# A change to a kernel

A Trainium2 kernel in raw Bass. Each change is traced through the code before it is run; then its result is given, and at the end why.

## The inputs

From the reference program:

~~~python
kernel_name = 'mk_gnn_resnorm_d4_gnn_r8_03eb74'
~~~

The reference program's inputs, by name, type and shape:

~~~text
x: float32 [1250, 1024]
src: int32 [21250]
dst: int32 [21250]
edge_type_8: int32 [21250]
L0_gnn_W: float32 [1024, 1024]
L0_gnn_b: float32 [1024]
L1_gnn_W_self0: float32 [1024, 1024]
L1_gnn_W_neigh0: float32 [1024, 1024]
L1_gnn_b0: float32 [1024]
L1_gnn_W_self1: float32 [1024, 1024]
L1_gnn_W_neigh1: float32 [1024, 1024]
L1_gnn_b1: float32 [1024]
L2_gnn_rms_w: float32 [1024]
L2_gnn_W_down: float32 [1024, 256]
L2_gnn_Wl: float32 [256, 256]
L2_gnn_Wr: float32 [256, 256]
L2_gnn_att: float32 [4, 64]
L2_gnn_W_up: float32 [256, 1024]
L3_gnn_weight: float32 [8, 1024, 1024]
L3_gnn_root: float32 [1024, 1024]
L3_gnn_bias: float32 [1024]
L3_gnn_w_gate: float32 [2048, 1024]
L3_gnn_b_gate: float32 [1024]
~~~

## The kernel

This version passes the check below. Parts that the changes do not touch are left out, as marked.

~~~python
from contextlib import ExitStack
import concourse.bass as bass
from concourse import mybir
F32 = mybir.dt.float32
F32R = mybir.dt.float32r
F16 = mybir.dt.float16
I32 = mybir.dt.int32
ALU = mybir.AluOpType
ACT = mybir.ActivationFunctionType
AX = mybir.AxisListType
N = 1250
D = 1024
NT = 10
EP = 125
# ... lines 15 to 20 stand in the diff
LN_EPS = 1e-5
RMS_EPS = 1e-6
NEG = -3.0e38
XS = 1024.0
KB = 1024
BASE = 16512
class Sem:
# ... lines 28 to 30 left out
class Queue:
    def __init__(self):
        self.items = []
        self.seen = {}
    def wait(self, tok):
        sem, v = tok
        if v > self.seen.get(sem, 0):
            self.seen[sem] = v
            self.items.append(lambda e: e.wait_ge(sem.h, v))
    def put(self, fn, deps, sem, k):
        last = {}
        for s, v in deps:
            last[s] = max(v, last.get(s, 0))
        for t in last.items():
            self.wait(t)
        if sem is None:
            self.items.append(fn)
            return None
        sem.n += k
        self.items.append(lambda e: fn(e).then_inc(sem.h, k))
        return (sem, sem.n)
    def run(self, e):
        for f in self.items:
            f(e)
def program(nc, x, src, dst, ety, w0, b0, ws0, wn0, bb0, ws1, wn1, bb1, rmsw, wdown, wl, wr, att, wup,
            wrel, root, bias, wgate, bgate, out):
    ctx = ExitStack()
    with ctx:
        def sem(name):
            return Sem(ctx.enter_context(nc.semaphore(name)))
        def at(name, shape, dt, kb):
            return nc.alloc_sbuf_tensor_at(name, shape, dt, offset=BASE + int(kb * KB))
        def dram(name, shape):
            return nc.dram_tensor(name, shape, F32, kind="Internal").ap()
        T0 = [dram(f"T0_{i}", (TPAD, N)) for i in range(3)]
        TR = dram("TR", (RPAD, N))
# ... lines 67 to 73 stand in the diff
        XR = dram("XR", (N, 256))
        PE, DV, AC, PL, SP = Queue(), Queue(), Queue(), Queue(), Queue()
        P, V, A, G = sem("P"), sem("V"), sem("A"), sem("G")
        dmas = []
        def dsem(name):
            s = sem(name)
            dmas.append(s)
            return s
        def pe(fn, *deps):
            return PE.put(fn, deps, P, 1)
        def dv(fn, *deps, chain=True):
            if chain:
                DV.wait((V, V.n))
            return DV.put(fn, deps, V, 1)
        def ac(fn, *deps):
            return AC.put(fn, deps, A, 1)
        def pl(fn, *deps):
            return PL.put(fn, deps, G, 1)
        def dma(q, s, o, i, *deps, scattered=False):
            return q.put(lambda e: e.dma_start(o, i, allow_slow_non_contiguous=scattered), deps, s, 16)
        def barrier(also=()):
            for q in (PE, DV, AC, SP):
                for s in (P, V, A, *bar_dmas, *also):
                    q.wait((s, s.n))
        banks = [ctx.enter_context(nc.psum_tensor(f"ps{i}", [128, 512], F32)) for i in range(8)]
        free = [[] for _ in range(8)]
        turn = [0]
        def bank(n=8):
            b = turn[0] % n
            turn[0] += 1
            return b, banks[b]
        def mm(b, ap, pairs, *deps):
            for t in (*free[b], *deps):
                PE.wait(t)
            n = len(pairs)
            for q, (l, r) in enumerate(pairs):
                f = (lambda e, l=l, r=r, q=q: e.matmul(ap, l, r, start=(q == 0), stop=(q == n - 1)))
                tok = PE.put(f, (), P if q == n - 1 else None, 1)
            return tok
        ident = at("ident", [128, 128], F32, 0)
# ... lines 114 to 116 left out
        bc = at("bc", [128, D], F32, 6)
# ... lines 118 to 126 left out
        onesr = at("onesr", [128, 2], F32R, 20.5625)
        deg = at("deg", [128, 10], F32, 20.625)
        dis = at("dis", [128, 10], F32, 20.6875)
        t10 = at("t10", [128, 2, 10], F32, 20.75)
        dinv = at("dinv", [128, 10], F32, 20.875)
        st = at("st", [128, 3, 2, 6], F32, 20.9375)
        mv = at("mv", [128, 3, 12], F32, 21.125)
# ... lines 134 to 142 stand in the diff
        g1 = pl(lambda e: e.memset(lmask[:, :], 1.0))
        pl(lambda e: e.affine_select(out=ident[:, :], in_=ident[:, :], compare_op=ALU.not_equal, fill=1.0, base=0,
                                     pattern=[[-1, 128]], channel_multiplier=1), g0)
        pl(lambda e: e.affine_select(out=lmask[:, :], in_=lmask[:, :], compare_op=ALU.is_gt, fill=0.0, base=0,
# ... lines 147 to 153 stand in the diff
            t_e = dma(SP, s_e, ei[:, n, :], a.rearrange("(p t) -> p t", t=ET))
        s_z0 = dsem("s_z0")
        for t in T0:
            t_z0 = dma(SP, s_z0, t.rearrange("(p a) (b f) -> p (a b) f", p=128, f=625),
                       zero[:, None, :].broadcast_to([128, 20, 625]), g_zero)
        s_w0 = dsem("s_w0")
        wnat = at("wnat", [128, 8, D], F32, O + 120)
        t_w0 = dma(SP, s_w0, wnat[:, :, :], w0.rearrange("(k p) n -> p k n", p=128))
        s_bc = dsem("s_bc")
# ... lines 163 to 168 stand in the diff
        dv(lambda e: e.scalar_tensor_tensor(out=key[:, 1, :], in0=ef[:, 2, :], scalar=float(N), in1=ef[:, 0, :],
                                            op0=ALU.mult, op1=ALU.add))
        t_key = dv(lambda e: e.scalar_tensor_tensor(out=key[:, 1, :], in0=key[:, 1, :], scalar=float(N),
                                                    in1=ef[:, 1, :], op0=ALU.mult, op1=ALU.add))
        t_adr = {}
        def dedupe(w, t0, n):
            for g in range(t0, t0 + n, 4):
                ts = list(range(g, min(g + 4, t0 + n)))
                b, ps = bank()
                for t in free[b]:
                    PE.wait(t)
                for m, t in enumerate(ts):
                    tok = mm(b, ps[0:EP, 125 * m:125 * m + 125],
                             [(key[:, w, t:t + 1].broadcast_to([EP, EP]), ident[0:EP, 0:EP])], t_key, g_const)
                for m, t in enumerate(ts):
                    pv = ps[0:EP, 125 * m:125 * m + 125]
                    dv(lambda e, pv=pv, t=t: e.tensor_scalar(
                        out=eqj[:, 0, :], in0=pv, scalar1=key[:, w, t:t + 1], scalar2=0.0, op0=ALU.is_equal,
                        op1=ALU.add, accum_out=cnt[:, w, t:t + 1]), tok)
                    last = dv(lambda e, pv=pv, t=t: e.scalar_tensor_tensor(
                        out=eqj[:, 1, :], in0=pv, scalar=key[:, w, t:t + 1], in1=lmask[0:EP, 0:125],
                        op0=ALU.is_equal, op1=ALU.mult, accum_out=dup[:, w, t:t + 1]))
# ... lines 191 to 207 left out
        s_t0 = [dsem(f"s_t0{i}") for i in range(3)]
# ... lines 209 to 216 left out
        s_xin = [dsem(f"s_xin{i}") for i in range(3)]
        s_xin_use = [[], [], []]
        bar_dmas = []
        def transpose_rows(i, tile, dst_t, deps, scale=None, use=None):
            r = ROWS[i]
            for h in range(2):
                b, ps = bank()
                for t in (*free[b], *deps):
                    PE.wait(t)
                for m in range(4):
                    k = 4 * h + m
                    f = (lambda e, k=k, m=m, ps=ps: e.transpose(
                        ps[:, 128 * m:128 * m + r], tile[0:r, 128 * k:128 * k + 128], ident[0:r, 0:r]))
                    tok = PE.put(f, (), P if m == 3 else None, 1)
                pv = ps[:, :].rearrange("p (m c) -> p m c", m=4)[:, :, 0:r]
                if scale is None:
                    free[b] = [ac(lambda e, pv=pv, h=h: e.activation(
                        dst_t[:, 4 * h:4 * h + 4, 128 * i:128 * i + r], pv, ACT.Copy), tok)]
                else:
                    for m in range(4):
                        k = 4 * h + m
                        free[b] = [ac(lambda e, pv=pv, k=k, m=m: e.mul(
                            dst_t[:, k, 128 * i:128 * i + r], pv[:, m, :], scale[:, k:k + 1]), tok)]
            return tok
        PE.wait(g_const)
# ... lines 242 to 245 left out
        for k in range(8):
            for h in range(2):
                b, ps = bank()
                for t in (*free[b], t_w0):
                    PE.wait(t)
# ... lines 251 to 258 left out
        for i in range(NT):
            r = ROWS[i]
            for j in range(2):
# ... lines 262 to 264 left out
                free[b] = [dv(lambda e, i=i, j=j, r=r, ps=ps: e.tensor_tensor(
                    yraw[0:r, i, 512 * j:512 * j + 512], ps[0:r, :], bc[0:r, 512 * j:512 * j + 512], ALU.add),
                    tok, t_b, chain=False)]
        for q in range(5):
            dedupe(1, 34 * q, 34)
        s_z1 = dsem("s_z1")
# ... lines 271 to 273 left out
        s_tr = dsem("s_tr")
        for t in range(ET):
            scatter(s_tr, TR, 1, t, RPAD * N - 1, t_z1, (s_tr, s_tr.n), t_adr[1, t])
        t_tr = (s_tr, s_tr.n)
        s_em = dsem("s_em")
# ... lines 279 to 281 left out
        bar_dmas = [s_w0, s_bc, *s_xin]
        barrier()
        bp = at("bp", [128, NT, N], F32R, O + 120)
        slab = [[at(f"slab{a}{i}", [128, N], F32, O + 5 * (3 * a + i)) for i in range(3)] for a in range(2)]
        s_sl = [[dsem(f"s_sl{a}{i}") for i in range(3)] for a in range(2)]
        used = [[], []]
        for i in range(NT):
            r, a = ROWS[i], i % 2
            toks = [dma(SP, s_sl[a][n], slab[a][n][0:r, :], T0[n][128 * i:128 * i + r, :], t_t0[n], *used[a])
                    for n in range(3)]
            dv(lambda e, a=a, r=r: e.tensor_tensor(slab[a][0][0:r, :], slab[a][0][0:r, :], slab[a][1][0:r, :], ALU.add),
               *toks)
            dv(lambda e, a=a, r=r: e.tensor_tensor(slab[a][0][0:r, :], slab[a][0][0:r, :], slab[a][2][0:r, :], ALU.add))
            dv(lambda e, a=a, r=r, i=i: e.tensor_tensor(
                slab[a][0][0:r, 128 * i:128 * i + r], slab[a][0][0:r, 128 * i:128 * i + r], ident[0:r, 0:r], ALU.add))
            used[a] = [dv(lambda e, a=a, r=r, i=i: e.tensor_copy(bp[0:r, i, :], slab[a][0][0:r, :]))]
        t_bp = used[1][0]
        def degrees(mat, dst, *deps):
            b, ps = bank()
            t0 = dv(lambda e: e.memset(dst[:, :], 1.0))
            for i in range(NT):
                tok = mm(b, ps[0:ROWS[i], 2 * i:2 * i + 2],
                         [(mat[0:ROWS[k], k, 128 * i:128 * i + ROWS[i]], onesr[0:ROWS[k], :]) for k in range(NT)], *deps)
            pv = ps[:, 0:20].rearrange("p (i c) -> p i c", c=2)
            dv(lambda e: e.tensor_copy(dst[:, 0:9], pv[:, 0:9, 0]), tok)
            free[b] = [dv(lambda e: e.tensor_copy(dst[0:98, 9:10], pv[0:98, 9:10, 0]), tok)]
        def rsqrt(y, v, t, deps=()):
            s = ac(lambda e: e.activation(y, v, ACT.Sqrt), (V, V.n), *deps)
            dv(lambda e: e.reciprocal(y, y), s)
            dv(lambda e: e.tensor_tensor(t, v, y, ALU.mult))
# ... lines 312 to 317 stand in the diff
        ylo = at("ylo", [128, NT, D], F32R, O + 80)
        yt = [at(f"yt{i}", [128, D], F32, O + 30 + 4 * i) for i in range(2)]
        for i in range(NT):
            r, a = ROWS[i], i % 2
            t0 = dv(lambda e, i=i, r=r, a=a: e.tensor_scalar(
                out=yt[a][0:r, :], in0=yraw[0:r, i, :], scalar1=dis[0:r, i:i + 1], scalar2=None, op0=ALU.mult))
            t1 = ac(lambda e, i=i, r=r, a=a: e.activation(yhi[0:r, i, :], yt[a][0:r, :], ACT.Copy), t0)
# ... lines 325 to 332 stand in the diff
            r = ROWS[i]
            for h in range(2):
                dv(lambda e, h=h: e.bn_stats(st[0:r, m, h, :], z[0:r, 512 * h:512 * h + 512]), *deps, chain=(h == 0))
            dv(lambda e: e.bn_aggr(mv[0:r, m, 0:2], st[0:r, m, :, :].rearrange("p a b -> p (a b)")))
            dv(lambda e: e.tensor_scalar(out=mv[0:r, m, 2:3], in0=mv[0:r, m, 1:2], scalar1=LN_EPS, scalar2=None,
                                         op0=ALU.add))
            rsqrt(mv[0:r, m, 3:4], mv[0:r, m, 2:3], mv[0:r, m, 4:5])
            return dv(lambda e: e.tensor_scalar(out=o[0:r, :], in0=z[0:r, :], scalar1=mv[0:r, m, 0:1],
                                                scalar2=mv[0:r, m, 3:4], op0=ALU.subtract, op1=ALU.mult))
        used = [[], []]
        for i in range(NT):
            r, a = ROWS[i], i % 2
            t_x = dma(SP, s_xr[a], xres[a][0:r, :], x[128 * i:128 * i + r, :], *used[a])
            for j in range(2):
                b, ps = bank()
                c = slice(512 * j, 512 * j + 512)
                tok = mm(b, ps[0:r, :], [(bp[0:ROWS[k], k, 128 * i:128 * i + r], y[0:ROWS[k], k, c])
                                         for k in range(NT) for y in (yhi, ylo)])
                free[b] = [dv(lambda e, i=i, r=r, a=a, c=c, ps=ps: e.scalar_tensor_tensor(
                    out=zt[a][0:r, c], in0=ps[0:r, :], scalar=dis[0:r, i:i + 1], in1=xres[a][0:r, c],
                    op0=ALU.mult, op1=ALU.add), tok, t_x, *used[a], chain=False)]
            t_n = layer_norm(i, zt[a], zt[a], a)
            t_o = dma(AC, s_xo[a], X1[128 * i:128 * i + r, :], zt[a][0:r, :], t_n)
            t_p = transpose_rows(i, zt[a], xT, [t_n])
            used[a] = [t_n, t_o, t_p]
        bar_dmas = [*s_xr, *s_xo]
        barrier()
        am = at("am", [128, NT, N], F32R, O + 40)
        for k in range(NT):
            rk = ROWS[k]
            for g in range(3):
                b, ps = bank()
                ds = list(range(4 * g, min(4 * g + 4, NT)))
                for t in free[b]:
                    PE.wait(t)
# ... lines 368 to 375 left out
        for k in range(NT):
            rk = ROWS[k]
# ... lines 378 to 383 left out
        barrier()
# ... lines 385 to 388 left out
        s_wb = [dsem(f"s_wb{i}") for i in range(3)]
        s_ho = [dsem(f"s_ho{i}") for i in range(4)]
# ... lines 391 to 398 left out
        def sage(ws, wn, bias_v, dest, relu):
            t_b = dma(SP, s_bc, bc[:, :], bias_v.rearrange("(a n) -> a n", a=1).broadcast_to([128, D]))
            for j in range(2):
                n1, t_n = load_w(wn, j)
                n2, t_s = load_w(ws, j)
                for i in range(NT):
# ... lines 405 to 408 left out
                    t1 = ac(lambda e, i=i, r=r, ps=ps: e.activation(hhi[0:r, i, :], ps[0:r, :], ACT.Copy), tok)
# ... lines 410 to 433 left out
        bar_dmas = [*s_wb, *s_ho, s_bc]
        sage(ws0, wn0, bb0, HD, True)
        barrier()
        lt = [at(f"lt{i}", [128, D], F32, O + 89 + 4 * i) for i in range(4)]
        s_lt = [dsem(f"s_lt{i}") for i in range(4)]
        used = [[], [], [], []]
        for i in range(NT):
            r, a = ROWS[i], i % 4
            t_l = dma(SP, s_lt[a], lt[a][0:r, :], HD[128 * i:128 * i + r, :], *used[a])
            used[a] = [transpose_rows(i, lt[a], xT, [t_l])]
        bar_dmas = [*s_lt]
        barrier()
        bar_dmas = [*s_wb, *s_ho, s_bc]
        sage(ws1, wn1, bb1, ZD, False)
        barrier()
# ... lines 449 to 452 left out
        s_zl = [dsem(f"s_zl{i}") for i in range(3)]
        s_x2 = [dsem(f"s_x2{i}") for i in range(3)]
        used = [[], [], []]
        for i in range(NT):
            r, a = ROWS[i], i % 3
            t0 = dma(SP, s_zl[a], zl[a][0:r, :], ZD[128 * i:128 * i + r, :], *used[a])
            t1 = dma(SP, s_zl[a], xl2[a][0:r, :], X1[128 * i:128 * i + r, :], *used[a])
            dv(lambda e, a=a, r=r: e.tensor_tensor(zl[a][0:r, :], zl[a][0:r, :], xl2[a][0:r, :], ALU.add), t0, t1)
            t_n = layer_norm(i, zl[a], zl[a], a)
            t_o = dma(AC, s_x2[a], X2[128 * i:128 * i + r, :], zl[a][0:r, :], t_n)
# ... lines 463 to 469 left out
            AC.wait(t_rw)
            t_p = transpose_rows(i, xn[a], xT, [t_s], scale=rw)
            used[a] = [t_n, t_s, t_o, t_p]
        bar_dmas = [*s_zl, *s_x2, s_bc]
        barrier()
# ... lines 475 to 483 left out
        s_wd = dsem("s_wd")
# ... lines 485 to 497 left out
        s_xl = dsem("s_xl")
        for i in range(NT):
# ... lines 500 to 506 left out
            t0 = dv(lambda e, i=i, r=r, ps=ps: e.tensor_copy(xrn[0:r, i, :], ps[0:r, 256:512]), chain=False)
# ... lines 508 to 519 left out
        for i0, i1, r in ((0, 9, 128), (9, 10, 98)):
            t_ed = diag_logits(dv, zg, zh, ed, atb, xlx, xrn, i0, i1, r, t_wd)
        s_ed = dsem("s_ed")
# ... lines 523 to 531 left out
        s_g = [dsem(f"s_g{i}") for i in range(2)]
        s_sc = dsem("s_sc")
        t_ee = {}
        used = [[], []]
# ... lines 536 to 541 left out
        for t in range(ET):
            a, m = (t // NB) % 2, t % NB
            for buf, tab, row in ((gl, XL, 0), (gr, XR, 1)):
                tok = PL.put(lambda e, buf=buf, tab=tab, row=row, a=a, m=m, t=t: e.indirect_dma_start(
                    out=buf[a][:, m, :], out_offset=None, in_=tab,
                    in_offset=bass.IndirectOffsetOnAxis(ap=ei[:, row, t:t + 1], axis=0)),
                    (t_xl, *used[a]), s_g[a], 16)
            if m == NB - 1:
# ... lines 550 to 552 left out
                used[a] = [last]
# ... lines 554 to 559 left out
        t_sc = (s_sc, s_sc.n)
        for k in range(NT):
            rk = ROWS[k]
            blk = (lambda k=k, rk=rk: am[0:rk, k, 128 * k:128 * k + rk])
            t_am = dv(lambda e, blk=blk, rk=rk: e.tensor_tensor(blk(), blk().bitcast(F32), ident[0:rk, 0:rk],
                                                                ALU.add), chain=False)
        bar_dmas = [s_wd, s_xl, s_ed, *s_g]
# ... lines 567 to 573 stand in the diff
        gT = at("gT", [128, 2, N], F32, O + 10)
        wu = at("wu", [128, 2, D], F32, O + 20)
        mx = at("mx", [128, 2, 4], F32, O + 28)
        rd = at("rd", [128, 2, 4], F32, O + 28.0625)
        s_eb = [dsem(f"s_eb{i}") for i in range(2)]
        t_wu = dma(SP, s_wd, wu[:, :, :], wup.rearrange("(k p) n -> p k n", p=128))
        t_exp, t_eb, eb_used, t_max = {}, {}, [[], []], {}
        pt_used = [[] for _ in range(NPT)]
        pb_used = [[] for _ in range(6)]
        pturn = [0]
        parts_of, t_sum, t_gn = {}, {}, {}
        def load_logits(i):
            r, a = ROWS[i], i % 2
            t_eb[i] = dma(SP, s_eb[a], eb[a][0:r, :, :], EM[128 * i:128 * i + r, :].rearrange("p (s h) -> p s h", h=4),
                          t_sc, *eb_used[a])
        def maxima(i):
            r, a = ROWS[i], i % 2
            t_max[i] = dv(lambda e: e.tensor_reduce(
                out=mx[0:r, a, :], in_=eb[a][0:r, :, :].rearrange("p s h -> p h s"), axis=AX.X, op=ALU.max, negate=True),
                t_eb[i], *eb_used[a], chain=False)
        def exponentials(i, h):
            r, a, n = ROWS[i], i % 2, (4 * i + h) % 6
# ... lines 596 to 599 left out
        def turn_over(i, h):
            r, s = ROWS[i], (4 * i + h) % 6
            parts_of[i, h] = []
            for g in range(3):
                ks = list(range(4 * g, min(4 * g + 4, NT)))
                b, ps = bank(6)
                for t in (*free[b], t_exp[i, h]):
                    PE.wait(t)
# ... lines 608 to 641 left out
        def turn_back(i):
            r = ROWS[i]
            b, ps = bank(6)
            for t in (*free[b], t_gn[i]):
                PE.wait(t)
# ... lines 647 to 658 left out
        for g, (i, h) in enumerate(heads):
# ... lines 660 to 667 left out
            if g > 0:
                weighted_sum(*heads[g - 1])
            if h == 1 and i > 0:
                normalise(i - 1)
            if h == 3 and i > 0:
                turn_back(i - 1)
        weighted_sum(NT - 1, 3)
# ... lines 675 to 834 stand in the diff
        @block.sync
        def _(e):
            SP.run(e)
        @block.tensor
        def _(e):
            PE.run(e)
        @block.vector
        def _(e):
            DV.run(e)
        @block.scalar
        def _(e):
            AC.run(e)
        @block.gpsimd
        def _(e):
            PL.run(e)
def diag_logits(dv, zg, zh, ed, atb, xlx, xrn, i0, i1, r, dep):
    for i in range(i0, i1):
        dv(lambda e, i=i: e.tensor_tensor(zg[0:r, i, :].rearrange("p (h d) -> p h d", h=4), xlx[0:r, i, :, 0:64],
                                          xrn[0:r, i, :].rearrange("p (h d) -> p h d", h=4), ALU.add), dep)
        dv(lambda e, i=i: e.scalar_tensor_tensor(out=zh[0:r, i, :], in0=zg[0:r, i, :], scalar=0.2, in1=zg[0:r, i, :],
                                                 op0=ALU.mult, op1=ALU.max))
        dv(lambda e, i=i: e.tensor_tensor(zg[0:r, i, :], zh[0:r, i, :], atb[0:r, :], ALU.mult))
        t = dv(lambda e, i=i: e.tensor_reduce(out=ed[0:r, i, :], in_=zg[0:r, i, :].rearrange("p (h d) -> p h d", h=4),
                                              axis=AX.X, op=ALU.add))
    return t
# ... lines 860 to 865 stand in the diff
    from concourse.bass_utils import run_bass_kernel_spmd
# ... lines 867 to 873 stand in the diff
    program(nc, *args)
    r = run_bass_kernel_spmd(nc, [arrays], core_ids=[0])
    return r.results[0]["out_0"]
~~~

## The check

Each version is built for the chip and then run in the instruction-level simulator with its race detector on. The run must end, and the outputs must be finite and agree with the reference within bounds. A version can fail by a data race, a semaphore race, a deadlock, NaN or inf, wrong values, a read of memory that it has not written, or a refusal by the build. The simulator fills memory that was never written with NaN and refuses most reads of bytes that still belong to an earlier tile.

## Change 1, to the kernel above

~~~diff
--- before.py
+++ after.py
@@ -15,6 +15,8 @@
 ET = 170
 NREL = 8
 ROWS = [128] * 9 + [98]
+HW = [640, 610]
+HC = [[(0, 384), (384, 256)], [(0, 384), (384, 226)]]
 CH = [(0, 418), (418, 416), (834, 416)]
 TPAD = 1280
 RPAD = 10240
@@ -67,7 +69,6 @@
         EM = dram("EM", (TPAD, N * 4))
         X1 = dram("X1", (N, D))
         X2 = dram("X2", (N, D))
-        X3 = dram("X3", (N, D))
         HD = dram("HD", (N, D))
         ZD = dram("ZD", (N, D))
         XL = dram("XL", (N, 256))
@@ -134,9 +135,14 @@
         rw = at("rw", [128, 8], F32, 21.3125)
         brel = at("brel", [128, 8], F32, 21.34375)
         bg = at("bg", [128, 8], F32, 21.375)
-        ones16 = at("ones16", [128, 128], F16, 21.4375)
-        O = 21.75
+        ident16 = at("ident16", [128, 128], F16, 21.4375)
         onesf = at("onesf", [128, 2], F32, 21.6875)
+        stb = at("stb", [128, NT, 2, 6], F32, 21.75)
+        mvb = at("mvb", [128, NT, 2], F32, 22.25)
+        rsd = at("rsd", [128, NT], F32, 22.34375)
+        vpe = at("vpe", [128, NT], F32, 22.40625)
+        nmr = at("nmr", [128, NT], F32, 22.46875)
+        O = 22.53125
         g_zero = pl(lambda e: e.memset(zero[:, :], 0.0))
         g_neg = pl(lambda e: e.memset(neg[:, :], NEG))
         g0 = pl(lambda e: e.memset(ident[:, :], 0.0))
@@ -147,7 +153,6 @@
                                      pattern=[[-1, 128]], channel_multiplier=1), g1)
         pl(lambda e: e.iota(trash_i[:, 0:1], pattern=[[0, 1]], base=N * N, channel_multiplier=1))
         pl(lambda e: e.iota(trash_i[:, 1:2], pattern=[[0, 1]], base=NREL * N * N, channel_multiplier=1))
-        pl(lambda e: e.memset(ones16[:, :], 1.0))
         g_const = pl(lambda e: e.memset(onesf[:, :], 1.0))
         s_e = dsem("s_e")
         for n, a in enumerate((src, dst, ety)):
@@ -163,6 +168,7 @@
         t_b = dma(SP, s_bc, bc[:, :], b0.rearrange("(a n) -> a n", a=1).broadcast_to([128, D]))
         t_ef = dv(lambda e: e.tensor_copy(ef[:, :, :], ei[:, :, :]), t_e)
         dv(lambda e: e.tensor_copy(trash[:, :], trash_i[:, :]), g_const, chain=False)
+        dv(lambda e: e.tensor_copy(ident16[:, :], ident[:, :]), chain=False)
         dv(lambda e: e.tensor_copy(onesr[:, :], onesf[:, :]), chain=False)
         dv(lambda e: e.scalar_tensor_tensor(out=key[:, 0, :], in0=ef[:, 1, :], scalar=float(N), in1=ef[:, 0, :],
                                             op0=ALU.mult, op1=ALU.add))
@@ -312,6 +318,16 @@
             dv(lambda e: e.tensor_tensor(t, t, y, ALU.mult))
             dv(lambda e: e.tensor_scalar(out=t, in0=t, scalar1=-0.5, scalar2=1.5, op0=ALU.mult, op1=ALU.add))
             return dv(lambda e: e.tensor_tensor(y, y, t, ALU.mult))
+        def stats(i, j, v, deps):
+            return dv(lambda e: e.bn_stats(stb[0:ROWS[i], i, j, :], v), *deps, chain=False)
+        def aggregate(i):
+            r = ROWS[i]
+            return dv(lambda e: e.bn_aggr(mvb[0:r, i, :], stb[0:r, i, :, :].rearrange("p a b -> p (a b)")))
+        def rstd(i0, i1):
+            dv(lambda e: e.tensor_scalar(out=vpe[:, i0:i1], in0=mvb[:, i0:i1, 1], scalar1=LN_EPS, scalar2=None, op0=ALU.add))
+            rsqrt(rsd[:, i0:i1], vpe[:, i0:i1], nmr[:, i0:i1])
+            return dv(lambda e: e.scalar_tensor_tensor(out=nmr[:, i0:i1], in0=mvb[:, i0:i1, 0], scalar=-1.0,
+                                                       in1=rsd[:, i0:i1], op0=ALU.mult, op1=ALU.mult))
         degrees(bp, deg, t_bp)
         rsqrt(dis[:, :], deg[:, :], t10[:, 0, :])
         yhi = at("yhi", [128, NT, D], F32R, O + 40)
@@ -325,8 +341,8 @@
             t_y = dv(lambda e, i=i, r=r, a=a: e.tensor_tensor(
                 ylo[0:r, i, :], yt[a][0:r, :], yhi[0:r, i, :].bitcast(F32), ALU.subtract), t1)
         barrier()
-        zt = [at(f"zt{i}", [128, D], F32, O + 170 + 4 * i) for i in range(2)]
-        xres = [at(f"xres{i}", [128, D], F32, O + 178 + 4 * i) for i in range(2)]
+        zt = [at(f"zt{i}", [128, D], F32, O + 169 + 4 * i) for i in range(2)]
+        xres = [at(f"xres{i}", [128, D], F32, O + 177 + 4 * i) for i in range(2)]
         s_xr = [dsem(f"s_xr{i}") for i in range(2)]
         s_xo = [dsem(f"s_xo{i}") for i in range(2)]
         def layer_norm(i, z, o, m, deps=()):
@@ -567,7 +583,7 @@
         barrier()
         eb = [at(f"eb{i}", [128, N, 4], F32, O + 123 + 19.75 * i) for i in range(2)]
         pb = [at(f"pb{i}", [128, N], F32, O + 30 + 4.90625 * i) for i in range(2)]
-        pb += [at(f"pb{i + 2}", [128, N], F32, O + 162.5 + 4.90625 * i) for i in range(4)]
+        pb += [at(f"pb{i + 2}", [128, N], F32, O + 163 + 4.90625 * i) for i in range(4)]
         NPT = 11
         pt = [at(f"pt{i}", [128, 4, 128], F32, O + 89 + 2 * i) for i in range(NPT)]
         gn = at("gn", [128, NT, 256], F32, O)
@@ -675,160 +691,240 @@
         normalise(NT - 1)
         turn_back(NT - 1)
         t_gT = (A, A.n)
+        z3 = [at(f"z3{i}", [128, D], F32, O + 123 + 4 * i) for i in range(NT)]
+        s_2l = dsem("s_2l")
+        t_2l = [dma(SP, s_2l, z3[i][0:ROWS[i], :], X2[128 * i:128 * i + ROWS[i], :], *eb_used[0],
+                    *(eb_used[1] if i > 3 else ())) for i in range(NT)][-1]
         bar_dmas = [*s_eb, s_wd]
         barrier()
+        mh = at("mh", [128, 8, 640], F32R, O)
+        ml = at("ml", [128, 8, 640], F32R, O + 20)
         xh = at("xh", [128, NT, D], F16, O + 40)
         xo = at("xo", [128, NT, D], F16, O + 60)
-        z3 = [at(f"z3{i}", [128, D], F32, O + 80 + 4 * i) for i in range(3)]
-        x2l = [at(f"x2l{i}", [128, D], F32, O + 92 + 4 * i) for i in range(3)]
-        xsc = [at(f"xsc{i}", [128, D], F32, O + 104 + 4 * i) for i in range(3)]
-        s_2l = [dsem(f"s_2l{i}") for i in range(3)]
-        s_3o = [dsem(f"s_3o{i}") for i in range(3)]
-        used = [[], [], []]
-        for i in range(NT):
-            r, a = ROWS[i], i % 3
-            t0 = dma(SP, s_2l[a], x2l[a][0:r, :], X2[128 * i:128 * i + r, :], *used[a])
-            for j in range(2):
-                b, ps = bank()
-                c = slice(512 * j, 512 * j + 512)
-                tok = mm(b, ps[0:r, :], [(gT[:, k, 128 * i:128 * i + r], wu[:, k, c]) for k in range(2)])
-                free[b] = [dv(lambda e, r=r, a=a, c=c, ps=ps: e.tensor_tensor(z3[a][0:r, c], ps[0:r, :], x2l[a][0:r, c], ALU.add),
-                              tok, t0, *used[a], chain=False)]
-            t_n = layer_norm(i, z3[a], z3[a], a)
-            t_o = dma(AC, s_3o[a], X3[128 * i:128 * i + r, :], z3[a][0:r, :], t_n)
-            t1 = ac(lambda e, r=r, a=a, i=i: e.mul(xsc[a][0:r, :], z3[a][0:r, :], XS), t_n, *used[a])
-            t1 = ac(lambda e, r=r, a=a, i=i: e.activation(xh[0:r, i, :], xsc[a][0:r, :], ACT.Copy), t1)
-            t2 = dv(lambda e, r=r, a=a, i=i: e.tensor_tensor(xo[0:r, i, :], xsc[a][0:r, :], xh[0:r, i, :], ALU.subtract), t1)
-            used[a] = [t_n, t_o, t2]
-        bar_dmas = [*s_2l, *s_3o]
-        barrier()
-        mt = at("mt", [128, 8, N], F32, O)
-        a16 = at("a16", [128, NT, N], F16, O + 80)
-        ar = [at(f"ar{i}", [128, N], F32, O + 104.5 + 5 * i) for i in range(2)]
-        acc = at("acc", [128, 8, N], F32, O + 114.5)
-        wq = [at(f"wq{i}", [128, 8, 256], F32, O + 154 + 8 * i) for i in range(3)]
-        ib = at("ib", [128, N], F32, O + 178)
-        s_ar = [dsem(f"s_ar{i}") for i in range(2)]
+        a16 = [at(f"a16{i}", [128, NT, 640], F16, O + 80 + 12.5 * i) for i in range(2)]
+        acc = at("acc", [128, 8, N], F32, O + 123)
+        wraw = [at(f"wraw{i}", [128, 8, 128], F32, O + 163 + 4 * i) for i in range(3)]
+        whl = [at(f"whl{i}", [128, 2, 8, 128], F32R, O + (105, 113, 175)[i]) for i in range(3)]
+        ar = [at(f"ar{i}", [128, 640], F32, 1 + 2.5 * i) for i in range(4)]
+        asum = at("asum", [128, 640], F32, 11)
+        ib = at("ib", [128, 640], F32, 13.5)
+        tmp = [at(f"tmp{i}", [128, 384], F32, 16 + 1.5 * i) for i in range(3)]
+        s_ar = [dsem(f"s_ar{i}") for i in range(4)]
         s_wq = [dsem(f"s_wq{i}") for i in range(3)]
         s_br = dsem("s_br")
         dma(SP, s_br, brel[:, :], bias.rearrange("(k p) -> p k", p=128), scattered=True)
         t_br = dma(SP, s_br, bg[:, :], bgate.rearrange("(k p) -> p k", p=128), scattered=True)
-        wq_used = [[], [], []]
-        ar_used = [[], []]
-        qturn = [0]
-        def load_q(w, c):
-            n = qturn[0] % 3
-            qturn[0] += 1
-            return n, dma(SP, s_wq[n], wq[n][:, :, :],
-                          w.rearrange("(k p) n -> p k n", p=128)[:, :, 256 * c:256 * c + 256], *wq_used[n])
-        a_free = []
-        def load_counts(rel):
-            for k in range(NT):
-                a, rk = k % 2, ROWS[k]
-                t0 = dma(SP, s_ar[a], ar[a][0:rk, :], TR[rel * N + 128 * k:rel * N + 128 * k + rk, :], t_tr, *ar_used[a])
-                tok = ac(lambda e, k=k, rk=rk, a=a: e.activation(a16[0:rk, k, :], ar[a][0:rk, :], ACT.Copy), t0, *a_free)
-                ar_used[a] = [tok]
-            return tok
-        def apply(w, first):
-            for q in range(4):
-                n, t_w = load_q(w, q)
-                for o in (2 * q, 2 * q + 1):
-                    for c0, cn in CH:
+        ar_used = [[] for _ in range(4)]
+        a_free = [[], []]
+        t_pad = [dv(lambda e, a=a: e.memset(a16[a][:, 9, :], 0.0), chain=False) for a in range(2)][-1]
+        halves = [(h, rel) for rel in range(NREL) for h in range(2)]
+        def load_counts(n, k):
+            (h, rel), q, rk = halves[n], (NT * n + k) % 4, ROWS[k]
+            w = HW[h]
+            t0 = dma(SP, s_ar[q], ar[q][0:rk, 0:w], TR[rel * N + 128 * k:rel * N + 128 * k + rk, 640 * h:640 * h + w],
+                     t_tr, *ar_used[q])
+            t = ac(lambda e: e.activation(a16[n % 2][0:rk, k, 0:w], ar[q][0:rk, 0:w], ACT.Copy), t0, t_pad, *a_free[n % 2])
+            ar_used[q] = [t]
+            return t
+        wlist = [wrel[rel, o] for h, rel in halves for o in range(8)]
+        wlist += [w[o] for _ in range(2) for w in (root, wgate[1], wgate[0]) for o in range(8)]
+        t_raw, t_hi, t_w = {}, {}, {}
+        raw_used = [[], [], []]
+        whl_used = [[], [], []]
+        def w_load(n):
+            if n < len(wlist):
+                t_raw[n] = dma(SP, s_wq[n % 3], wraw[n % 3][:, :, :], wlist[n], *raw_used[n % 3])
+        def w_hi(n):
+            if n < len(wlist):
+                t_hi[n] = ac(lambda e: e.activation(whl[n % 3][:, 0, :, :], wraw[n % 3][:, :, :], ACT.Copy),
+                             t_raw[n], *whl_used[n % 3])
+        def w_lo(n):
+            if n < len(wlist):
+                t_w[n] = dv(lambda e: e.tensor_tensor(whl[n % 3][:, 1, :, :], wraw[n % 3][:, :, :],
+                                                      whl[n % 3][:, 0, :, :].bitcast(F32), ALU.subtract),
+                            t_hi[n], chain=False)
+                raw_used[n % 3] = [t_w[n]]
+        for n in range(3):
+            w_load(n)
+        ones = at("ones", [128, 128], F32, 0.5)
+        dv(lambda e: e.memset(ones[:, :], 1.0))
+        dv(lambda e: e.memset(mvb[:, :, :], 1.0))
+        for i in range(NT):
+            r = ROWS[i]
+            for j in range(2):
+                b, ps = bank()
+                c = slice(512 * j, 512 * j + 512)
+                tok = mm(b, ps[0:r, :], [(gT[:, k, 128 * i:128 * i + r], wu[:, k, c]) for k in range(2)], t_gT, t_wu)
+                free[b] = [dv(lambda e, r=r, i=i, c=c, ps=ps: e.tensor_tensor(z3[i][0:r, c], ps[0:r, :], z3[i][0:r, c], ALU.add),
+                              tok, t_2l, chain=False)]
+                stats(i, j, z3[i][0:r, c], free[b])
+            aggregate(i)
+            t_cnt = load_counts(0, i)
+            if i in (4, 9):
+                t_rs = rstd(i - 4, i + 1)
+                for q in range(i - 4, i + 1):
+                    r = ROWS[q]
+                    t1 = ac(lambda e, r=r, q=q: e.activation(z3[q][0:r, :], z3[q][0:r, :], ACT.Identity,
+                                                             scale=rsd[0:r, q:q + 1], bias=nmr[0:r, q:q + 1]), t_rs)
+                    t1 = ac(lambda e, r=r, q=q: e.mul(xh[0:r, q, :], z3[q][0:r, :], XS), t1)
+                    t_x3 = dv(lambda e, r=r, q=q: e.scalar_tensor_tensor(
+                        out=xo[0:r, q, :], in0=z3[q][0:r, :], scalar=XS, in1=xh[0:r, q, :], op0=ALU.mult,
+                        op1=ALU.subtract), t1, chain=False)
+        t_m = [[], []]
+        def split_m(f, c, o0, cn, src_ap, *deps):
+            t = ac(lambda e: e.activation(mh[:, f, o0:o0 + cn], src_ap, ACT.Copy), *deps)
+            t = dv(lambda e: e.tensor_tensor(ml[:, f, o0:o0 + cn], src_ap, mh[:, f, o0:o0 + cn].bitcast(F32),
+                                             ALU.subtract), t, chain=False)
+            t_m[c] = [t]
+            return t
+        step = [0]
+        def weigh(h, evac, *deps):
+            for o in range(8):
+                n = step[0]
+                step[0] += 1
+                w_hi(n + 2)
+                w_load(n + 3) if n + 3 not in t_raw else None
+                hi, lo = whl[n % 3][:, 0], whl[n % 3][:, 1]
+                for c, (o0, cn) in enumerate(HC[h]):
+                    b, ps = bank()
+                    tok = mm(b, ps[:, 0:cn], [p for k in range(8) for p in (
+                        (hi[:, k, :], mh[:, k, o0:o0 + cn]), (hi[:, k, :], ml[:, k, o0:o0 + cn]),
+                        (lo[:, k, :], mh[:, k, o0:o0 + cn]))], t_w[n], *t_m[c])
+                    evac(o, c, 640 * h + o0, o0, cn, b, ps, tok)
+                whl_used[n % 3] = [tok]
+                w_lo(n + 2)
+                yield o
+        tmp_n = [0]
+        t_acc = {}
+        for n in range(2):
+            w_hi(n)
+            w_lo(n)
+        def add_scaled(rel):
+            def evac(o, c, c0, o0, cn, b, ps, tok):
+                q = tmp_n[0] % 3
+                tmp_n[0] += 1
+                t = dv(lambda e: e.tensor_tensor(tmp[q][:, 0:cn], ps[:, 0:cn], ib[:, o0:o0 + cn], ALU.mult), tok, chain=False)
+                free[b] = [t]
+                if rel == 0:
+                    dv(lambda e: e.tensor_scalar(out=acc[:, o, c0:c0 + cn], in0=tmp[q][:, 0:cn], scalar1=brel[:, o:o + 1],
+                                                 scalar2=None, op0=ALU.add), t, t_br, t_x3)
+                else:
+                    dv(lambda e: e.tensor_tensor(acc[:, o, c0:c0 + cn], tmp[q][:, 0:cn], acc[:, o, c0:c0 + cn], ALU.add), t)
+            return evac
+        def total_counts(n, t):
+            return dv(lambda e: e.tensor_reduce(out=asum[:, 0:HW[halves[n][0]]],
+                                                in_=a16[n % 2][:, :, 0:HW[halves[n][0]]].rearrange("p k d -> p d k"),
+                                                axis=AX.X, op=ALU.add), t)
+        t_as = total_counts(0, t_cnt)
+        for n, (h, rel) in enumerate(halves):
+            av = a16[n % 2]
+            for f in range(8):
+                for c, (o0, cn) in enumerate(HC[h]):
+                    b, ps = bank()
+                    tok = mm(b, ps[:, 0:cn], [(x[0:ROWS[k], k, 128 * f:128 * f + 128], av[0:ROWS[k], k, o0:o0 + cn])
+                                              for k in range(NT) for x in (xh, xo)], t_cnt, t_x3)
+                    free[b] = [split_m(f, c, o0, cn, ps[:, 0:cn], tok)]
+                if f == 0:
+                    for o0, cn in HC[h]:
                         b, ps = bank()
-                        oo = 128 * (o % 2)
-                        tok = mm(b, ps[:, 0:cn], [(wq[n][:, k, oo:oo + 128], mt[:, k, c0:c0 + cn]) for k in range(8)],
-                                 t_w, t_mt)
-                        if first:
-                            free[b] = [dv(lambda e, o=o, c0=c0, cn=cn, ps=ps: e.tensor_scalar(
-                                out=acc[:, o, c0:c0 + cn], in0=ps[:, 0:cn], scalar1=brel[:, o:o + 1], scalar2=None,
-                                op0=ALU.add), tok, t_br, chain=False)]
-                        else:
-                            free[b] = [dv(lambda e, o=o, c0=c0, cn=cn, ps=ps: e.tensor_tensor(
-                                acc[:, o, c0:c0 + cn], ps[:, 0:cn], acc[:, o, c0:c0 + cn], ALU.add),
-                                tok, t_acc, chain=False)]
-                wq_used[n] = [tok]
-        t_acc = (V, 0)
-        for rel in range(NREL):
-            t_a = load_counts(rel)
-            for c0, cn in CH:
-                b, ps = bank()
-                tok = mm(b, ps[:, 0:cn], [(ones16[0:ROWS[k], :], a16[0:ROWS[k], k, c0:c0 + cn]) for k in range(NT)], t_a)
-                dv(lambda e, c0=c0, cn=cn, ps=ps: e.tensor_scalar(
-                    out=ib[:, c0:c0 + cn], in0=ps[:, 0:cn], scalar1=1.0, scalar2=XS, op0=ALU.max, op1=ALU.mult), tok)
-                free[b] = [dv(lambda e, c0=c0, cn=cn: e.reciprocal(ib[:, c0:c0 + cn], ib[:, c0:c0 + cn]))]
-            t_ib = free[b][0]
-            for c0, cn in CH:
-                for f in range(8):
+                        tok = mm(b, ps[:, 0:cn], [(ones[:, :], asum[:, o0:o0 + cn])], t_as)
+                        dv(lambda e, o0=o0, cn=cn, ps=ps: e.tensor_scalar(
+                            out=ib[:, o0:o0 + cn], in0=ps[:, 0:cn], scalar1=1.0, scalar2=XS, op0=ALU.max, op1=ALU.mult), tok)
+                        free[b] = [dv(lambda e, o0=o0, cn=cn: e.reciprocal(ib[:, o0:o0 + cn], ib[:, o0:o0 + cn]))]
+            a_free[n % 2] = [(P, P.n)]
+            for o in weigh(h, add_scaled(rel)):
+                if n + 1 < len(halves):
+                    if o < 5:
+                        load_counts(n + 1, 2 * o)
+                        t_cnt = load_counts(n + 1, 2 * o + 1)
+                    if o == 6:
+                        t_as = total_counts(n + 1, t_cnt)
+        zx = at("zx", [128, 8, 640], F32, O + 80)
+        zz = [at(f"zz{i}", [128, 384], F32, 1 + 1.5 * i) for i in range(3)]
+        on = [at(f"on{i}", [128, D], F32, O + 80 + 4 * i) for i in range(5)]
+        s_out = dsem("s_out")
+        t_out = ()
+        def x_turned(o, tiles, ps):
+            for m, i in enumerate(tiles):
+                r = ROWS[i]
+                for q, x in enumerate((xh, xo)):
+                    PE.items.append(lambda e, m=m, i=i, r=r, q=q, x=x: e.matmul(
+                        ps[:, 128 * m:128 * m + r], x[0:r, i, 128 * o:128 * o + 128], ident16[0:r, 0:r],
+                        start=(q == 0), stop=(q == 1))) if (m, q) != (len(tiles) - 1, 1) else None
+            return PE.put(lambda e: e.matmul(ps[:, 128 * m:128 * m + r], x[0:r, i, 128 * o:128 * o + 128],
+                                             ident16[0:r, 0:r], start=False, stop=True), (), P, 1)
+        for h in range(2):
+            tiles = [[5 * h, 5 * h + 1, 5 * h + 2], [5 * h + 3, 5 * h + 4]]
+            for f in range(8):
+                for c, (o0, cn) in enumerate(HC[h]):
                     b, ps = bank()
-                    tok = mm(b, ps[:, 0:cn], [(h[0:ROWS[k], k, 128 * f:128 * f + 128], a16[0:ROWS[k], k, c0:c0 + cn])
-                                              for k in range(NT) for h in (xh, xo)], t_a)
-                    t_mt = dv(lambda e, f=f, c0=c0, cn=cn, ps=ps: e.tensor_tensor(
-                        mt[:, f, c0:c0 + cn], ps[:, 0:cn], ib[:, c0:c0 + cn], ALU.mult), tok, t_ib, chain=False)
-                    free[b] = [t_mt]
-            a_free = [tok]
-            apply(wrel[rel], rel == 0)
-            t_acc = (V, V.n)
-        bar_dmas = [*s_ar, *s_wq, s_br]
-        barrier()
-        x3l = [at(f"x3l{i}", [128, D], F32, O + 40 + 4 * i) for i in range(4)]
-        s_3l = [dsem(f"s_3l{i}") for i in range(4)]
-        used = [[], [], [], []]
-        for i in range(NT):
-            r, a = ROWS[i], i % 4
-            t_l = dma(SP, s_3l[a], x3l[a][0:r, :], X3[128 * i:128 * i + r, :], *used[a])
-            used[a] = [transpose_rows(i, x3l[a], mt, [t_l])]
-        t_mt = (A, A.n)
-        apply(root, False)
-        t_u = (V, V.n)
-        bar_dmas = [*s_3l, *s_wq]
-        barrier()
-        rT = at("rT", [128, 8, N], F32, O + 40)
-        th = [at(f"th{i}", [128, 418], F32, O + 80 + 2 * i) for i in range(3)]
-        zz = [at(f"zz{i}", [128, 418], F32, O + 86 + 2 * i) for i in range(3)]
-        used = [[], [], []]
-        nq = 0
-        for q in range(4):
-            n1, t1 = load_q(wgate[0:D, :], q)
-            n2, t2 = load_q(wgate[D:2 * D, :], q)
-            for o in (2 * q, 2 * q + 1):
-                oo = 128 * (o % 2)
-                for c0, cn in CH:
+                    for t in free[b]:
+                        PE.wait(t)
+                    tok = x_turned(f, tiles[c], ps)
+                    free[b] = [split_m(f, c, o0, cn, ps[:, 0:cn], tok)]
+            def add_root(o, c, c0, o0, cn, b, ps, tok):
+                free[b] = [dv(lambda e: e.scalar_tensor_tensor(
+                    out=acc[:, o, c0:c0 + cn], in0=ps[:, 0:cn], scalar=1.0 / XS, in1=acc[:, o, c0:c0 + cn],
+                    op0=ALU.mult, op1=ALU.add), tok)]
+                t_acc[o, c] = free[b][0]
+            def keep_zx(o, c, c0, o0, cn, b, ps, tok):
+                free[b] = [dv(lambda e: e.tensor_scalar(
+                    out=zx[:, o, o0:o0 + cn], in0=ps[:, 0:cn], scalar1=1.0 / XS, scalar2=bg[:, o:o + 1],
+                    op0=ALU.mult, op1=ALU.add), tok, *t_out, t_br, chain=False)]
+            def gate(o, c, c0, o0, cn, b, ps, tok):
+                q = tmp_n[0] % 3
+                tmp_n[0] += 1
+                bx, px = bank()
+                for t in free[bx]:
+                    PE.wait(t)
+                tx = x_turned(o, tiles[c], px)
+                t = ac(lambda e: e.activation(tmp[q][:, 0:cn], acc[:, o, c0:c0 + cn], ACT.Tanh), (V, V.n))
+                t1 = dv(lambda e: e.tensor_tensor(zz[q][:, 0:cn], ps[:, 0:cn], zx[:, o, o0:o0 + cn], ALU.add), tok, chain=False)
+                free[b] = [t1]
+                t2 = dv(lambda e: e.scalar_tensor_tensor(
+                    out=tmp[q][:, 0:cn], in0=px[:, 0:cn], scalar=-1.0 / XS, in1=tmp[q][:, 0:cn], op0=ALU.mult,
+                    op1=ALU.add), t, tx, chain=False)
+                t3 = dv(lambda e: e.tensor_tensor(zz[q][:, 0:cn], zz[q][:, 0:cn], tmp[q][:, 0:cn], ALU.mult), t1, t2)
+                free[bx] = [dv(lambda e: e.scalar_tensor_tensor(
+                    out=acc[:, o, c0:c0 + cn], in0=px[:, 0:cn], scalar=2.0 / XS, in1=zz[q][:, 0:cn], op0=ALU.mult,
+                    op1=ALU.add), t3)]
+            for o in weigh(h, add_root):
+                pass
+            for o in weigh(h, keep_zx):
+                pass
+            for f in range(8):
+                for c, (o0, cn) in enumerate(HC[h]):
+                    split_m(f, c, o0, cn, acc[:, f, 640 * h + o0:640 * h + o0 + cn], t_acc[f, c], (P, P.n))
+            for o in weigh(h, gate):
+                pass
+            t_r = (V, V.n)
+            for m, i in enumerate(range(5 * h, 5 * h + 5)):
+                r = ROWS[i]
+                for j in range(2):
                     b, ps = bank()
-                    a = nq % 3
-                    nq += 1
-                    tok = mm(b, ps[:, 0:cn], [(wq[n1][:, k, oo:oo + 128], acc[:, k, c0:c0 + cn]) for k in range(8)] +
-                             [(wq[n2][:, k, oo:oo + 128], mt[:, k, c0:c0 + cn]) for k in range(8)], t1, t2)
-                    t3 = ac(lambda e, a=a, o=o, c0=c0, cn=cn: e.activation(th[a][:, 0:cn], acc[:, o, c0:c0 + cn], ACT.Tanh),
-                            *used[a])
-                    dv(lambda e, a=a, o=o, cn=cn, c0=c0: e.tensor_tensor(
-                        th[a][:, 0:cn], th[a][:, 0:cn], mt[:, o, c0:c0 + cn], ALU.subtract), t3, chain=False)
-                    free[b] = [dv(lambda e, a=a, o=o, cn=cn, ps=ps: e.scalar_tensor_tensor(
-                        out=zz[a][:, 0:cn], in0=ps[:, 0:cn], scalar=bg[:, o:o + 1], in1=th[a][:, 0:cn],
-                        op0=ALU.add, op1=ALU.mult), tok)]
-                    t4 = dv(lambda e, a=a, o=o, c0=c0, cn=cn: e.scalar_tensor_tensor(
-                        out=rT[:, o, c0:c0 + cn], in0=mt[:, o, c0:c0 + cn], scalar=2.0, in1=zz[a][:, 0:cn],
-                        op0=ALU.mult, op1=ALU.add))
-                    used[a] = [t4]
-            wq_used[n1] = [tok]
-            wq_used[n2] = [tok]
-        t_r = (V, V.n)
-        on = [at(f"on{i}", [128, D], F32, O + 92 + 4 * i) for i in range(3)]
-        s_out = [dsem(f"s_out{i}") for i in range(3)]
-        used = [[], [], []]
-        for i in range(NT):
-            r, a = ROWS[i], i % 3
-            for h in range(2):
-                b, ps = bank()
-                for t in (*free[b], t_r):
-                    PE.wait(t)
-                for m in range(4):
-                    f = (lambda e, m=m, h=h, ps=ps, i=i, r=r: e.transpose(
-                        ps[0:r, 128 * m:128 * m + 128], rT[:, 4 * h + m, 128 * i:128 * i + r], ident[:, :]))
-                    tok = PE.put(f, (), P if m == 3 else None, 1)
-                free[b] = [ac(lambda e, h=h, ps=ps, r=r, a=a: e.activation(
-                    on[a][0:r, 512 * h:512 * h + 512], ps[0:r, :], ACT.Copy), tok, *used[a])]
-            t_n = layer_norm(i, on[a], on[a], a, deps=[(A, A.n)])
-            used[a] = [dma(SP, s_out[a], out[128 * i:128 * i + r, :], on[a][0:r, :], t_n)]
+                    for t in (*free[b], t_r):
+                        PE.wait(t)
+                    for q in range(4):
+                        f = (lambda e, q=q, j=j, ps=ps, i=i, r=r: e.transpose(
+                            ps[0:r, 128 * q:128 * q + 128], acc[:, 4 * j + q, 128 * i:128 * i + r], ident[:, :]))
+                        tok = PE.put(f, (), P if q == 3 else None, 1)
+                    t = ac(lambda e, j=j, ps=ps, r=r, m=m: e.activation(
+                        on[m][0:r, 512 * j:512 * j + 512], ps[0:r, :], ACT.Copy), tok, t_r)
+                    free[b] = [t]
+                    stats(i, j, on[m][0:r, 512 * j:512 * j + 512], (t,))
+                aggregate(i)
+            t_rs = rstd(5 * h, 5 * h + 5)
+            for m, i in enumerate(range(5 * h, 5 * h + 5)):
+                r = ROWS[i]
+                if m % 2:
+                    t = ac(lambda e, r=r, i=i, m=m: e.activation(
+                        on[m][0:r, :], on[m][0:r, :], ACT.Identity, scale=rsd[0:r, i:i + 1], bias=nmr[0:r, i:i + 1]),
+                        t_rs, (A, A.n))
+                else:
+                    t = dv(lambda e, r=r, i=i, m=m: e.tensor_scalar(
+                        out=on[m][0:r, :], in0=on[m][0:r, :], scalar1=mvb[0:r, i, 0:1], scalar2=rsd[0:r, i:i + 1],
+                        op0=ALU.subtract, op1=ALU.mult), (A, A.n), chain=False)
+                t_out = (dma(SP, s_out, out[128 * i:128 * i + r, :], on[m][0:r, :], t),)
         for s in dmas:
             SP.wait((s, s.n))
         block = ctx.enter_context(nc.Block())
@@ -860,6 +956,7 @@
 _INS = ["x", "src", "dst", "edge_type_8", "L0_gnn_W", "L0_gnn_b", "L1_gnn_W_self0", "L1_gnn_W_neigh0", "L1_gnn_b0",
         "L1_gnn_W_self1", "L1_gnn_W_neigh1", "L1_gnn_b1", "L2_gnn_rms_w", "L2_gnn_W_down", "L2_gnn_Wl", "L2_gnn_Wr",
         "L2_gnn_att", "L2_gnn_W_up", "L3_gnn_weight", "L3_gnn_root", "L3_gnn_bias", "L3_gnn_w_gate", "L3_gnn_b_gate"]
+_TILED = ("L3_gnn_weight", "L3_gnn_root", "L3_gnn_w_gate")
 def kernel(**inputs):
     import numpy as np
     import concourse.bacc as bacc
@@ -867,7 +964,11 @@
     nc = bacc.Bacc("TRN2", target_bir_lowering=False, num_devices=1)
     arrays, args = {}, []
     for name in _INS:
-        a = np.ascontiguousarray(inputs[name])
+        a = np.asarray(inputs[name])
+        if name in _TILED:
+            a = a.reshape(-1, 8, 128, 8, 128).transpose(0, 3, 2, 1, 4)
+            a = a[0] if len(a) == 1 else a
+        a = np.ascontiguousarray(a)
         arrays[f"in_{name}"] = a
         args.append(nc.dram_tensor(f"in_{name}", a.shape, mybir.dt.from_np(a.dtype), kind="ExternalInput").ap())
     args.append(nc.dram_tensor("out_0", (N, D), F32, kind="ExternalOutput").ap())
~~~

### Trace

1. Hunks in order.
   - `HW`, `HC` split the 1250 columns into 640 + 610, in pieces of 384, 256 and 226.
   - DRAM `X3` goes.
   - `ones16` becomes `ident16`; `stb`, `mvb`, `rsd`, `vpe`, `nmr` are added; `O` moves from 21.75 to 22.53125.
   - The Pool memset of `ones16` goes, and a DV copy fills `ident16`.
   - `stats`, `aggregate`, `rstd` are new.
   - `zt`/`xres` move down 1 KiB, `pb[2..5]` up 0.5.
   - The tail is rewritten: prefetch of X2 into ten `z3`, split weights `whl`, split features `mh`/`ml`, double `a16`, DV count sums, and gate and output per half.
   - The host retiles three weights.

2. Space. `ident16` takes 256 B, 21.4375 to 21.6875, where `onesf` starts. `stb` is 480 B, ending 22.21875; `mvb` 80 B ends before 22.34375; `nmr` ends at 22.508, below `O`. The top printed tile is `xres[1]`, ending at O+185 = 207.53125 KiB = 212512 B. With BASE 16512 that is 229024 B against 224 KiB = 229376 B, so 352 B remain. `bp` is 50000 B from O+120, ending O+168.83, and `zt` starts at O+169. `eb[1]` ends O+162.28 and `pb[2]` starts at O+163. `pb[5]` ends at O+182.625. Tiles at unseen lines are not judged.

3. Tail layout. `mh` O..20, `ml` 20..40, `xh` 40..60, `xo` 60..80, `a16` 80..105, `whl[0..1]` 105..121, `acc` 123..162.06, `wraw` 163..175, `whl[2]` 175..183. Low tiles: `ones` 0.5..1, `ar` 1..11, `asum` to 13.5, `ib` to 16, `tmp` to 20.5, below `onesr` at 20.5625. `ident` at 0..0.5 survives.

4. Does the early X2 load hit live `eb`? `z3[3]` ends O+139 inside `eb[0]`; `z3[4]` spans 139..143 and crosses into `eb[1]` at 142.75. The condition `i > 3` adds `eb_used[1]` exactly there. `z3[9]` ends at 163, where `pb[2]` now begins. All ten share `s_2l`, but the consumer waits for the total, 160. The lines filling `eb_used` are left out; `load_logits` relies on the same tokens.

5. `gT` (O+10) and `wu` (O+20) lie under `mh`/`ml` and are read by the z3 matmuls. The first `split_m` write waits `tok` of a later matmul. The Trainium skill's TensorE page says matmuls complete in program order, so those reads are over. The `ml` write waits on that AC copy.

6. Statistics. `mvb` is memset to 1.0 before the loop, so `rstd` over 128 partitions reads written bytes in tile 9's rows 98..127. `stats` is unchained but carries `free[b]` or `t`; `aggregate` and `rstd` chain. The `nmr` product waits on the final `rsd` write, and AC waits `t_rs`. The trip i=4 covers columns 0..4 and i=9 covers 5..9. `xo` is z3*XS minus `xh`, after `t1`.

7. Counts. For n=0, k=0..9 use `ar` slots 0,1,2,3,0,1,2,3,0,1; n=1 starts at slot 2, each guarded by `ar_used`. `a16[.][:, 9, :]` is zeroed first (`t_pad`), and later copies touch only rows 0..97, so `total_counts` sums zeros below. Since n%2 equals h, width 610 always uses the second buffer. Can AC refill `a16[0]` for n=2 while DV still sums it? `a_free` is a P token after the `ones` matmul, which waited `t_as`; the DV read is covered.

8. `asum` is rewritten at o=6 with a chained DV op; DV had already waited on the matmul reading it. `ib` is read unchained by `add_scaled`, but `tok` follows `t_m`, a V token later than both reciprocals. That closes the read-after-write the Trainium skill warns DRAIN does not cover.

9. Weights. At step 0: hi(2), load(3), matmuls with `t_w[0]`, lo(2). Load(3) waits `raw_used[0]` = `t_w[0]`. At step 5, hi(7) reuses slot 1 after step 4's token. At step 174, hi(176) is past the 176 entries and is skipped. The count agrees: 16*8 + 2*3*8 = 176. Host order [g,o,p,k,c] matches `wraw` [128,8,128]; `wgate[1]` pairs with x and `wgate[0]` with acc, as before.

10. Can queues lock? SP's load(n+3) needs `t_w[n]`, placed on DV two steps earlier. AC's hi(n+2) needs PE step n-1. PE step n needs lo(n), placed at the end of step n-2. No edge points forward.

11. `acc` over `z3`: rel 0 writes wait `t_x3`, the last reader of z3, and each earlier AC read precedes it. Both halves carry it. Scaling: `ps*ib` with ib = 1/(max(count,1)*XS) commutes with the weight product per column; brel is added once.

12. `x_turned`: for h=1, tiles 5,6,7 fill 384 and 8,9 fill 128+98 = 226. Each region's start matmul clears the bank's bits, but the previous region has already finished both products, so its data stays. The returned lambda sees final m, i, r and x = `xo`; the skipped append is exactly that one.

13. Gate. `split_m` from `acc` waits `t_acc` and `(P, P.n)`, so `mh` is not overwritten under the zx matmuls. Tanh writes `tmp` after `(V, V.n)`, and t2 waits it. Result: 2x/XS plus (z)(tanh - x/XS), the earlier formula. `px` and `ps` are both read by DV only; in `split_m` the DV read of the bank follows the AC read, so there is no PSUM collision.

14. `zx` and `on` share O+80..100. `on` is written after `t_r`; the h=1 `keep_zx` waits `t_out`, count 80, covering all five output DMAs. `zz` overlays `ar[0..1]`, whose AC reads lie behind the count matmuls. AC's in-place normalise waits `t_rs`, after the DV stats reads.

15. Operands: F32R operands pair with F32R, written as F32R by AC or DV; F16 pairs with F16; widths stay at most 512. The loop lambdas bind their variables or sit in functions with own parameters.

16. No fault was met. The riskiest new access is the prefetch into `z3` over `eb`, closed by `*(eb_used[1] if i > 3 else ())`; next is `zx` over `on`, closed by `*t_out`. What remains is unseen tile placement under the larger `O`, with only 352 B above the printed top. The forecast is a pass.

Verdict before the run: it passes the check (chance of passing: 82 in 100).

### Result

The version passed the check.

## Why change 1 passed

A near version failed with a data race:

~~~text
PsumBankConflict: PSUM bank conflict (core 0): Activation READ(ps0) and the earlier DVE READ(ps0) both use PSUM bank 0, partitions 0-31, and nothing orders them: the earlier instruction is DVE instruction #2886 and engine Activation is only synchronized with DVE instructions through #2885.
Prior Instruction I-26216 : DVE BNStats wait:S[P]>=1487 out=[dt.float32@stb_75_set:[[120, 128], [1, 6]]] in=[dt.float32@ps0_set:[[512, 128], [1, 512]]]  update:S[V]++1
Current Instruction I-28859 : ACT Activation wait:S[V]>=2885 out=[dt.float32@on0_200_set:[[1024, 128], [1, 512]]] in=[dt.float32@ps0_set:[[512, 128], [1, 512]], 0, 1, 0] func=ActivationFunctionType.Copy  update:S[A]++1
~~~

From that version to this one:

~~~diff
--- before.py
+++ after.py
@@ -911,5 +911,6 @@
                     t = ac(lambda e, j=j, ps=ps, r=r, m=m: e.activation(
                         on[m][0:r, 512 * j:512 * j + 512], ps[0:r, :], ACT.Copy), tok, t_r)
-                    free[b] = [t, stats(i, j, ps[0:r, :], (tok,))]
+                    free[b] = [t]
+                    stats(i, j, on[m][0:r, 512 * j:512 * j + 512], (t,))
                 aggregate(i)
             t_rs = rstd(5 * h, 5 * h + 5)
~~~

The easiest place to break is the output block, where ScalarE and VectorE both need each transposed row block. The `activation` into `on[m][0:r, 512 * j:512 * j + 512]` is the bank's only reader. Its token `t` gates `stats(i, j, on[m][0:r, 512 * j:512 * j + 512], (t,))`, which reads the SBUF copy, and `free[b] = [t]` makes the next transpose into that bank wait for that reader.

The near version had `stats(i, j, ps[0:r, :], (tok,))`. Both readers then waited only on the transpose and on earlier work. The message names the pair: BNStats, DVE #2886, and the `on0` Activation, both on `ps0`. The Activation waits `S[V]>=2885`, evidently `t_r`, the value reached just before that BNStats. Listing both tokens in `free[b]` protected the bank's next writer but did not order the two readers.

The deciding rule comes from the message: reads of one bank and partition group by two engines must be ordered. The Trainium skill's PSUM page agrees, counting reads against reads as a collision on one bank and quadrant. It reports error status 1004 and wrong data on trn2 for overlapping accesses; neither version was run on a chip here.

Elsewhere `split_m` has two readers of one bank, but its DV read waits for the AC token.

The trace in hindsight. The forecast was right, but no step closed the deciding place. Step 13 checked bank readers for `gate` and `split_m` only; step 14 treated the `on` tiles for reuse and in-place normalisation, and never said that the output transposes' bank has one reader.

Step 2 is false in "`pb[5]` ends at O+182.625": it starts at O+177.71875 and holds 5000 B, so it ends at about O+182.602. No collision follows.

Steps 2 and 4 rested partly on left-out lines: unseen tile placement under the larger `O`, and the filling of `eb_used`. The pass settles both for the simulator's check, as it does the queue order of step 10.

To carry over. When a statistics or similar pass is added beside a copy out of PSUM on another engine, check that one reader waits for the other or reads the SBUF copy; listing both tokens for the bank's next writer does not order the two reads.
